# A change to a kernel

A Trainium2 kernel in raw Bass. Each change is traced through the code before it is run; then its result is given, and at the end why.

## The inputs

From the reference program:

~~~python
kernel_name = 'mk_flamingo_gated_d1_seqx_r4_3f2243'
~~~

The reference program's inputs, by name, type and shape:

~~~text
x: float32 [8, 112, 512]
ctx_2048: float32 [8, 375, 512]
g_xattn: float32 [1]
g_ffn: float32 [1]
L0_xattn_ln_w: float32 [512]
L0_xattn_ln_b: float32 [512]
L0_xattn_wq: float32 [2048, 512]
L0_xattn_wq_scale: float32 []
L0_xattn_q_in_scale: float32 [512]
L0_xattn_wqx: float32 [2048, 512]
L0_xattn_wqx_scale: float32 []
L0_xattn_qx_in_scale: float32 [512]
L0_xattn_wk: float32 [1024, 512]
L0_xattn_wk_scale: float32 []
L0_xattn_k_in_scale: float32 [512]
L0_xattn_wv: float32 [1024, 512]
L0_xattn_wv_scale: float32 []
L0_xattn_v_in_scale: float32 [512]
L0_xattn_w_kv_x: float32 [2048, 512]
L0_xattn_qln_w: float32 [128]
L0_xattn_qln_b: float32 [128]
L0_xattn_kln_w: float32 [128]
L0_xattn_kln_b: float32 [128]
L0_xattn_qxln_w: float32 [128]
L0_xattn_qxln_b: float32 [128]
L0_xattn_kxln_w: float32 [128]
L0_xattn_kxln_b: float32 [128]
L0_xattn_wproj: float32 [512, 4096]
L0_xattn_proj_w_scale: float32 []
L0_xattn_proj_in_scale: float32 []
L0_xattn_proj_smooth: float32 [4096]
L0_ffn_Wr: float32 [512, 8]
L0_ffn_Wg: float32 [8, 512, 512]
L0_ffn_Wu: float32 [8, 512, 512]
L0_ffn_Wd: float32 [8, 512, 512]
~~~

## The kernel

This version passes the check below. Parts that the changes do not touch are left out, as marked.

~~~python
from contextlib import ExitStack
import concourse.bass as bass
from concourse import mybir
F32 = mybir.dt.float32
F32R = mybir.dt.float32r
BF16 = mybir.dt.bfloat16
U16 = mybir.dt.uint16
U32 = mybir.dt.uint32
ALU = mybir.AluOpType
ACT = mybir.ActivationFunctionType
AX = mybir.AxisListType.X
P = 128
B, T, D = 8, 112, 512
TC, NC = 375, 3
CT = TC // NC
KB = D // P
NH, G, HD = 16, 8, 128
HPG = NH // G
GP = 4
HP = NH // GP
NT = B * T
EX, FF = 8, 512
FB = FF // P
HALF = NT // 2
TJ = NT // P
# ... lines 26 to 29 left out
FP8_MAX = 448.0
TINY, UP = (127 - 6) << 7, (4 << 7) + (1 << 6)
CQ, CQX, CK, CKX, CVX, CV = 0, 512, 1024, 1280, 1536, 1792
WC = 2048
USED = ((CQ, CQX), (CQX, CK), (CK, CKX), (CV, WC), (CKX, CV))
# ... lines 35 to 39 left out
def transformer_block(nc, x, ctxT, vecs, scalars, smooth, w_in, wproj, Wr, Wg, Wu, Wd, out):
    catd = nc.dram_tensor("cat_scratch", (GP * B, P, 8 * T), BF16)
    cat_w = catd.ap() if hasattr(catd, "ap") else catd
    normed = nc.dram_tensor("normed_rows", (NT, D), F32).ap()
    with ExitStack() as top:
        def sb(ctx, name, shape, dt=F32):
            return ctx.enter_context(nc.sbuf_tensor(name, shape, dt))
        def ps(ctx, name, shape, dt=F32):
            return ctx.enter_context(nc.psum_tensor(name, shape, dt))
        def sem(ctx, name):
            return ctx.enter_context(nc.semaphore(name))
        vec = sb(top, "vec", [P, NV])
        scal = sb(top, "scal", [P, 8])
        gate = sb(top, "gate", [P, 2])
        proj_scale = sb(top, "proj_scale", [P, 1])
        ident = sb(top, "ident", [P, P])
        mhalf = sb(top, "mhalf", [P, 16])
        epst = sb(top, "epst", [P, 16])
        shared = sb(top, "shared", [P, KB * WC])
# ... lines 59 to 64 stand in the diff
            wsc = sb(c, "wsc", [P, 4, KB])
# ... lines 66 to 75 stand in the diff
        self.raw = shared[:, :].rearrange("p (k n) -> p k n", k=KB)
        self.mean = sb(c, "w_mean", [P, KB, LNC // HD])
        self.in_done = [sem(c, f"w_in_done{k}") for k in range(KB)]
        self.seen = sem(c, "w_seen")
        self.sum = sem(c, "w_sum")
        self.mu = sem(c, "w_mu")
        self.cen = sem(c, "w_cen")
    def fetch(self, sp, g, k):
        sp.dma_start(self.raw[:, k, :], self.w_in[g, :, k, :]).then_inc(self.in_done[k], 16)
    def means(self, v, g, k):
        mean = self.mean[:, bass.ds(k, 1), :].rearrange("p a b -> p (a b)")
        v.wait_ge(self.in_done[k], 16 * (g + 2))
        v.wait_ge(self.cen, 4 * g + k + 1)
        v.sem_inc(self.seen, 1)
# ... lines 90 to 94 left out
    def centre(self, act, g, k, part):
        if part == 0:
# ... lines 97 to 99 left out
        for h in range(4 * part, 4 * part + 4):
            cols = self.raw[:, block_k, h * HD:(h + 1) * HD].rearrange("p a b -> p (a b)")
            mean = self.mean[:, block_k, h:h + 1].rearrange("p a b -> p (a b)")
            if h < CKX // HD:
                n = 0 if h < CQX // HD else 1 if h < CK // HD else 2
# ... lines 105 to 107 left out
        if part == 2:
            cols = self.raw[:, block_k, CV:WC].rearrange("p a b -> p (a b)")
            act.activation(cols, cols, ACT.Copy, scale=self.wsc[:, 3, block_k]).then_inc(self.cen, 1)
class SplitWeights:
# ... lines 112 to 122 left out
    def slot(self, half, e, n):
        at = (e + 1) % 2 * KB
        return flat(half[n][:, at:at + KB, :])
    def low(self, v, e, n):
        v.wait_ge(self.h_done[n], e + 1)
        v.tensor_tensor(self.slot(self.lo, e, n), flat(self.raw[n][:, :, :]),
                        self.slot(self.hi, e, n).bitcast(F32), ALU.subtract).then_inc(self.l_done[n], 1)
class Results:
    def __init__(self, c, sb, sem, catd):
        self.catd = catd
        self.held = sb(c, "results", [P, 4 * 8 * T], BF16)
# ... lines 134 to 147 left out
    def rounded(self, v, t):
# ... lines 149 to 153 left out
        v.tensor_tensor(self.cat[:, :], y[:, :], self.e[:, :], ALU.subtract).then_inc(self.ct_done, 1)
# ... lines 155 to 157 left out
def normed_rows(shared):
    return shared[:, KB * WC - TJ * D:].rearrange("p (j d) -> p j d", j=TJ)
def normed_channels(shared):
    return shared[:, 0:KB * NT].rearrange("p (k n) -> p k n", k=KB)
def flat(ap):
    return ap.rearrange("p a b -> p (a b)")
def cat_tile(shared):
    return shared[:, 4 * D:4 * D + B * 4 * T].bitcast(BF16).rearrange("p (b n) -> p b n", b=B)
def lin(pos):
    return B * pos[0] + pos[1]
def before(pos):
    g, u = pos
    return (g, u - 1) if u > 0 else (g - 1, B - 1)
def tile_before(pos):
    g, u = pos
    return (g, u - 1) if u > 0 else (g - 1, TJ - 1)
def has_tile(pos):
    return pos[1] < TJ
def turn_of(pos, j):
    return (j + 3) % 6 if pos == FIRST else j
def pj_no(pos, j):
    return PJ0 + 46 * pos[0] + 6 * pos[1] + turn_of(pos, j) + 1 - (0 if has_tile(pos) else 2)
def st_no(pos, j):
    return ST0 + 45 * pos[0] + 6 * pos[1] + turn_of(pos, j) + 1 - (0 if has_tile(pos) else 3)
def rd_no(pos, j):
    return 3 * TJ * pos[0] + 3 * pos[1] + j + 1
def tr_no(pos, n):
    return TR0 + 77 * pos[0] + 10 * pos[1] + n + 1 - (0 if has_tile(pos) else 3)
# ... lines 186 to 194 stand in the diff
    smg = sb(c, "smg", [P, 8])
    c_raw = sb(c, "c_raw", [P, NC, KB, CT])
    c_hi = sb(c, "c_hi", [P, NC, KB, CT], F32R)
    c_lo = sb(c, "c_lo", [P, NC, KB, CT], F32R)
    xqs = sb(c, "xqs", [P, 4, KB, P], F32R)
    nq = sb(c, "nq", [P, 512])
    nqx = sb(c, "nqx", [P, 512])
    nk = sb(c, "nk", [P, 256])
    nkx = sb(c, "nkx", [P, NC, 256])
    val = sb(c, "val", [P, 2, 256])
    sq = sb(c, "sq", [P, 2, 512])
    sqx = sb(c, "sqx", [P, 2 * HD], BF16)
    re = sb(c, "re", [P, 4, 2, P], BF16)
# ... lines 208 to 214 left out
    smr = sb(c, "smr", [P, GP, 8])
# ... lines 216 to 218 left out
    valx = work[:, at:at + 2 * NC * 256].rearrange("p (a k n) -> p a k n", a=2, k=NC)
    at += 2 * NC * 256
    pcrossT = work[:, at:at + NC * HP * T].rearrange("p (k h t) -> p k h t", k=NC, h=HP)
    xs = work[:, 0:TJ * D].rearrange("p (j d) -> p j d", j=TJ)
    ss = sb(c, "ss", [P, 16])
    va = sb(c, "va", [P, 16])
    rs = sb(c, "rs", [P, 16])
    qT = sb(c, "qT", [P, 2, HP, T])
    qxT = sb(c, "qxT", [P, 2, HP, T])
    kT = sb(c, "kT", [P, 2, 2, T])
    kxT = sb(c, "kxT", [P, 2, TC])
    nmax = sb(c, "nmax", [P, 8])
    lsum = sb(c, "lsum", [P, 8])
# ... lines 232 to 238 stand in the diff
    p_cross = bank[:, 5:7, :]
    p_out = bank[:, 7, :]
    pt = bank[:, :, :].rearrange("p (k a) n -> p k (a n)", k=KB)
    vec_in = sem(c, "vec_in")
    x_in = [sem(c, f"x_in{j}") for j in range(TJ)]
    const_done = sem(c, "const_done")
    pool_self = sem(c, "pool_self")
    bn_done = sem(c, "bn_done0")
    ag_done = sem(c, "ag_done0")
    stat_done = sem(c, "stat_done")
    rstd_pow = sem(c, "rstd_pow0")
    rstd_done = sem(c, "rstd_done")
    normed = sem(c, "normed")
# ... lines 252 to 265 left out
    pj_rdy = sem(c, "pj_rdy")
    pj_done = sem(c, "pj_done")
    rd_done = sem(c, "rd_done")
    va_done = sem(c, "va_done")
    rs_done = sem(c, "rs_done")
    ln_done = sem(c, "ln_done")
    tr_rdy = sem(c, "tr_rdy")
    t_done = sem(c, "t_done")
    pt_done = sem(c, "pt_done")
    ss_rdy = sem(c, "ss_rdy")
    ms_done = sem(c, "ms_done")
    es_done = sem(c, "es_done")
    ns_done = sem(c, "ns_done")
    sx_rdy = sem(c, "sx_rdy")
    mx_done = sem(c, "mx_done")
# ... lines 281 to 286 stand in the diff
    def passes(eng, step):
        step(FIRST, None, 0, "first", None)
        for gp in range(GP - 1):
            for u in range(1, B):
                k = u - 2 if 2 <= u < 2 + KB else None
                step((gp, u), (gp, u - 1), gp + 1, {TJ - 1: "queries", B - 1: "keys"}.get(u), k)
            step((gp + 1, 0), (gp, B - 1), gp + 1, "new", None)
# ... lines 294 to 299 stand in the diff
        return p_self if g == 1 and t[1] >= B - 2 and (t[1] < B - 1 or t[0] == GP - 1) else p_out
    def own_columns(eng, k):
        eng.wait_ge(weights.mu, k + 1)
        for n, (lo, hi) in enumerate(USED[:3]):
            heads = w_raw[:, k, lo:hi].rearrange("p (h d) -> p h d", d=HD)
            mean = weights.mean[:, k, lo // HD:hi // HD].unsqueeze(2).to_broadcast([P, (hi - lo) // HD, HD])
            eng.scalar_tensor_tensor(out=heads, in0=heads, scalar=weights.wsc[:, n, k:k + 1], in1=mean,
                                     op0=ALU.mult, op1=ALU.add)
        cols = w_raw[:, k, CV:WC]
        eng.tensor_scalar(cols, cols, weights.wsc[:, 3, k:k + 1], None, ALU.mult).then_inc(w_cen, 1)
    def split_low(eng, n):
        lo, hi = USED[n]
        return eng.tensor_tensor(w_lo[:, :, lo:hi], w_raw[:, :, lo:hi], w_hi[:, :, lo:hi].bitcast(F32), ALU.subtract)
    @block.sync
    def _(sp):
        def load_w(gp):
# ... lines 316 to 318 left out
            for k in range(KB):
                weights.fetch(sp, gp, k)
# ... lines 321 to 332 left out
        sp.dma_start(w_raw[:, :, CKX:CV], weights.w_in[0, :, :, CKX:CV]).then_inc(wx_in, 16)
        for k in range(NC):
            load_c(0, 0, k)
        for k in range(KB):
            sp.dma_start(w_raw[:, k, 0:CKX], weights.w_in[0, :, k, 0:CKX]).then_inc(weights.in_done[k], 16)
            sp.dma_start(w_raw[:, k, CV:WC], weights.w_in[0, :, k, CV:WC]).then_inc(weights.in_done[k], 16)
        for gp in range(GP):
            s0 = gp * B
            for b in range(2):
                for k in range(NC if s0 + b > 0 else 0):
                    load_c(s0 + b, b, k)
                if gp > 0:
                    results.store(sp, s0 + b - 2)
            if gp + 1 < GP:
                load_w(gp + 1)
            else:
                for n in range(len(USED)):
                    sp.wait_ge(wl_done[n], GP)
                    sp.wait_ge(wh_done[n], GP)
                for n in range(4):
                    sp.dma_start(shared[:, n * D:(n + 1) * D], wproj[0, n]).then_inc(wp_load[n], 16)
                sp.wait_ge(cat_out, 16 * (B + 1))
                sp.dma_start(cat_tile(shared), catd[0:B].rearrange("b p n -> p b n")
                             ).then_inc(cat_load[0], 16)
            with sp.Fori(2, B) as b:
                for k in range(NC):
                    load_c(s0 + b, b, k)
                results.store(sp, s0 + b - 2)
    @block.gpsimd
    def _(pool):
        pool.sem_inc(cl_done, 3)
        pool.memset(ident[:, :], 0.0).then_inc(pool_self, 1)
        pool.memset(mhalf[:, :], -0.5).then_inc(pool_self, 1)
        pool.memset(epst[:, :], EPS).then_inc(pool_self, 1)
        pool.wait_ge(pool_self, 3)
        pool.affine_select(out=ident[:, :], in_=ident[:, :], compare_op=ALU.not_equal, fill=1.0,
                           base=0, pattern=[[-1, P]], channel_multiplier=1).then_inc(const_done, 1)
        for j in range(TJ):
            one = slice(j, j + 1)
            pool.wait_ge(stat_done, j + 1)
            pool.tensor_tensor(root[:, one], mv[:, j, 1:2], mhalf[:, 0:1], ALU.pow).then_inc(rstd_pow, 1)
# ... lines 374 to 377 left out
        def rstd(s, j):
# ... lines 379 to 381 left out
            else:
                pool.wait_ge(pj_done, pj_no(s, j))
            pool.tensor_tensor(va[0:rows, lo:hi], ss[0:rows, lo:hi], epst[0:rows, lo:hi],
# ... lines 385 to 388 left out
            elif s is not FIRST:
                pool.wait_ge(ln_done, st_no(tile_before(s), j))
            pool.tensor_tensor(rs[0:rows, lo:hi], va[0:rows, lo:hi], mhalf[0:rows, lo:hi],
                               ALU.pow).then_inc(rs_done, 1)
        def c_low(s, k):
            pool.wait_ge(ch_done, 3 * (lin(s) + 1) + k + 1)
            pool.wait_ge(pj_rdy, pj_no(before(s), 3 + k))
            pool.tensor_tensor(flat(c_lo[:, k, :, :]), flat(c_raw[:, k, :, :]),
                               flat(c_hi[:, k, :, :]).bitcast(F32), ALU.subtract).then_inc(cl_done, 1)
        def step(s, t, g, change, k):
            if s is None:
# ... lines 400 to 405 left out
            elif has_tile(s):
# ... lines 407 to 411 left out
                if s[1] == TJ - 1:
                    c_low((s[0], B - 1), 0)
# ... lines 414 to 422 left out
    def _(act):
        act.sem_inc(weights.cen, 4)
        act.sem_inc(ch_done, 3)
        act.sem_inc(pj_done, PJ0)
# ... lines 427 to 429 left out
        def w_high(g, n, change):
            if change != "first":
                u, j = ((TJ - 1, 0), (TJ - 1, 1), (TJ - 1, 2), (B - 1, 2), (B - 1, 5))[n]
                act.wait_ge(pj_rdy, pj_no((g - 1, u), j))
# ... lines 434 to 438 left out
            act.activation(w_hi[:, :, lo:hi], w_raw[:, :, lo:hi], ACT.Copy).then_inc(wh_done[n], 1)
        def c_high(s, k):
            act.wait_ge(c_in_done[k], 16 * (lin(s) + 1))
            act.wait_ge(pj_rdy, pj_no(before(s), 3 + k))
            act.activation(flat(c_hi[:, k, :, :]), flat(c_raw[:, k, :, :]), ACT.Copy).then_inc(ch_done, 1)
        def squares(s, j, n):
# ... lines 445 to 450 left out
            act.activation(sq[:, j % 2, 0:n], p_proj[:, j % 2, 0:n], ACT.Square,
                           scale=float(HD) ** -0.5).then_inc(pj_done, 1)
        def summed_squares(s, j):
            act.wait_ge(va_done, st_no(before(s), j))
            act.wait_ge(pj_done, pj_no(s, j) - 1)
            rows, lo, hi = STAT[j]
            kept = sqx if j >= 3 else sq[:, j % 2, :]
            for h in range(hi - lo):
                part = slice(h * HD, (h + 1) * HD)
                last = act.activation(kept[0:rows, part], p_proj[0:rows, j % 2, part], ACT.Square,
                                      scale=float(HD) ** -0.5, accum_out=ss[0:rows, lo + h:lo + h + 1])
            last.then_inc(pj_done, 1)
        def take(s, j):
            bank, par = p_proj[:, j % 2, :], s[1] % 2
            act.wait_ge(pj_rdy, pj_no(s, j))
            if j >= 3:
                act.wait_ge(tr_rdy, tr_no(before(s), 4))
            elif has_tile(s) and s is not FIRST:
                act.wait_ge(tr_rdy, tr_no(tile_before(s), j))
            if j < 2:
                act.activation((nq, nqx)[j][:, :], bank, ACT.Copy)
                squares(s, j, 512)
            elif j == 2:
                act.wait_ge(ou_rdy, 2 * lin(s))
                own = act.activation(val[0:T, par, :], bank[0:T, 256:512], ACT.Copy)
                if has_tile(s):
                    act.activation(nk[:, :], bank[:, 0:256], ACT.Copy)
                    squares(s, j, 256)
                else:
                    own.then_inc(pj_done, 1)
            else:
                act.activation(nkx[0:CT, j - 3, :], bank[0:CT, 0:256], ACT.Copy)
                act.activation(valx[0:CT, par, j - 3, :], bank[0:CT, 256:512], ACT.Copy)
# ... lines 484 to 517 left out
        def scaled_inputs(k):
            for n in range(4):
                last = act.activation(xq[:, n, k, :], pt[:, k, 0:NT], ACT.Identity, bias=xof[:, n, k:k + 1],
                                      scale=xsc[:, n, k:k + 1])
            last.then_inc(y_done, 1)
        def last_step(s, t, g, change):
            turned(t, 0)
            turned(t, 1)
            take(s, 2)
            turned(t, 2)
            c_high(s, 1)
            if change == "keys": w_high(g, 2, change)
            turned(t, 3)
            exp_self(t)
            exp_cross(t, 0)
            exp_cross(t, 1)
            c_high(s, 2)
            turned(t, 4)
            take(s, 3)
            if change == "keys": w_high(g, 3, change)
            take(s, 4)
# ... lines 539 to 544 stand in the diff
            if A and not has_tile(s):
                return last_step(s, t, g, change)
            if change == "new": w_high(g, 4, change)
            if Qt: turned(t, 0)
            if A: take(s, 0)
            if Qt: turned(t, 1)
            if Qt: turned(t, 2)
            if A: c_high(s, 0)
            if Q: turned(t, 3)
            if not A and Q: turned(t, 4)
            if A: take(s, 1)
            if A: c_high(s, 1)
            if Q: exp_self(t)
            if Q: exp_cross(t, 0)
# ... lines 559 to 565 left out
            if k is not None: weights.centre(act, g, k, 0)
            if change == "queries": w_high(g, 0, change)
            if A: take(s, 4)
            if k is not None: weights.centre(act, g, k, 1)
            if k is not None: weights.centre(act, g, k, 2)
            if change == "queries": w_high(g, 1, change)
            if A and s[1] == TJ - 1: c_high((s[0], B - 1), 0)
# ... lines 573 to 592 left out
        act.activation(gate[:, :], scal[:, S_GX:S_GF + 1], ACT.Tanh).then_inc(scal_done, 1)
        for j in range(TJ):
            act.wait_ge(rstd_done, j + 1)
            act.activation(xs[:, j, :], xs[:, j, :], ACT.Identity, bias=shift[:, j:j + 1],
                           scale=root[:, j:j + 1]).then_inc(normed, 1)
# ... lines 598 to 600 left out
    def _(pe):
        pe.sem_inc(pj_rdy, PJ0)
# ... lines 603 to 606 left out
        def of_tokens(out, n, rows, lo, w, g, *blocks):
            if g is not None:
                for block in blocks: pe.wait_ge(wh_done[block], g + 1)
            for i in range(2 * KB):
                k = i % KB
                if g is not None and i == KB:
                    for block in blocks: pe.wait_ge(wl_done[block], g + 1)
                m = pe.matmul(out, xqs[:, n, k, 0:rows], (w_hi, w_lo)[i // KB][:, k, lo:lo + w],
                              start=(i == 0), stop=(i == 2 * KB - 1))
            return m
        def project(s, j, g=None):
            pe.wait_ge(pj_done, pj_no(s, j) - (1 if j == 0 and s == (0, 1) else 2))
            bank = p_proj[:, j % 2, :]
# ... lines 620 to 623 left out
            if j < 2:
                m = of_tokens(bank, j, P, (CQ, CQX)[j], 512, g, j)
            elif j == 2:
                if has_tile(s):
                    of_tokens(bank[:, 0:256], 2, P, CK, 256, g, 2)
                m = of_tokens(bank[0:T, 256:512], 3, T, CV, 256, g, 3)
            else:
                ch = j - 3
                if g is not None and ch == 0: pe.wait_ge(wh_done[4], g + 1)
                pe.wait_ge(ch_done, 3 * (lin(s) + 1) + ch + 1)
                for i in range(3 * KB):
                    k = i % KB
                    a, w = ((c_hi, w_hi), (c_lo, w_hi), (c_hi, w_lo))[i // KB]
                    if i == KB: pe.wait_ge(cl_done, 3 * (lin(s) + 1) + ch + 1)
                    if i == 2 * KB and g is not None and ch == 0: pe.wait_ge(wl_done[4], g + 1)
                    m = pe.matmul(bank[0:CT, :], a[:, ch, k, :], w[:, k, CKX:CV],
                                  start=(i == 0), stop=(i == 3 * KB - 1))
            m.then_inc(pj_rdy, 1)
# ... lines 642 to 652 left out
        def turn(t, n):
            pe.wait_ge(ln_done, st_no(t, (0, 1, 2, 5, 5)[n]))
            bank_free(t, n)
            if n < 3:
                src = (nq, nqx, nk)[n]
                for h in range((4, 4, 2)[n]):
                    m = pe.transpose(turn_bank(n)[:, h * P:(h + 1) * P], src[:, h * P:(h + 1) * P], ident[:, :])
            else:
                for k in range(NC):
                    m = pe.transpose(turn_bank(n)[:, k * CT:(k + 1) * CT],
                                     nkx[0:CT, k, (n - 3) * P:(n - 2) * P], ident[0:CT, 0:CT])
# ... lines 664 to 678 left out
        def turn_self(t):
            pe.wait_ge(ns_done, lin(t) + 2)
            for h in range(HP):
                m = pe.transpose(p_self[0:T, h * T:(h + 1) * T], pself[0:T, h, :], ident[0:T, 0:T])
            m.then_inc(tr_rdy, 1)
        def turn_cross(t, h):
            pe.wait_ge(nx_done, 4 * (lin(t) + 1) + h + 1)
            bank_free(t, 6 + h)
            for k in range(NC):
                m = pe.transpose(p_tr[0:CT, 1 - h % 2, k * T:(k + 1) * T], pcross[0:T, h, k * CT:(k + 1) * CT],
                                 ident[0:T, 0:T])
            m.then_inc(tr_rdy, 1)
        def outputs(t, g):
            par = t[1] % 2
            pe.wait_ge(pt_done, 5 * (lin(t) + 1) + (3, 5)[g])
            pe.wait_ge(pj_done, pj_no(t, 2 if t == FIRST else 5))
            out = out_bank(t, g)
            if out is p_out:
                pe.wait_ge(ya_done, 2 * (lin(t) + 1) + g)
            else:
                pe.wait_ge(pt_done, 5 * (lin(t) + 1) + 1)
            pe.matmul(out[:, 0:HPG * T], val[0:T, par, g * P:(g + 1) * P],
                      flat(pselfT[0:T, HPG * g:HPG * (g + 1), :]), start=True, stop=True)
            for k in range(NC):
                m = pe.matmul(out[:, HPG * T:2 * HPG * T], valx[0:CT, par, k, g * P:(g + 1) * P],
# ... lines 704 to 709 stand in the diff
            project(s, 2)
            turn(t, 2)
            project(s, 3)
            turn(t, 3)
            score_self(t)
            score_cross(t, 0)
            score_cross(t, 1)
            turn(t, 4)
            project(s, 4)
            turn_self(t)
            turn_cross(t, 0)
            score_cross(t, 2)
            turn_cross(t, 1)
# ... lines 723 to 728 left out
        def step(s, t, g, change, k):
            A, Q = s is not None, t is not None
# ... lines 731 to 737 left out
            if change != "new":
                g = None
            if A: project(s, 0, g)
            if Qt: turn(t, 0)
            if Qt: turn(t, 1)
            if A: project(s, 1, g)
            if Qt: turn(t, 2)
            if Q: turn(t, 3)
            if not A: turn(t, 4)
            if not A: score_self(t)
            if A: project(s, 2, g)
            if A and Q: score_self(t)
            if Q: score_cross(t, 0)
# ... lines 751 to 756 stand in the diff
            if Q: turn_cross(t, 1)
# ... lines 758 to 767 stand in the diff
            for k in range(KB):
                m = pe.transpose(pt[:, k, j * P:(j + 1) * P], xs[:, j, k * P:(k + 1) * P], ident[:, :])
            m.then_inc(tr_done, 1)
        passes(pe, step)
    @block.vector
    def _(v):
        v.sem_inc(ln_done, ST0)
        v.sem_inc(pt_done, 5)
        v.sem_inc(ms_done, 1)
        v.sem_inc(ns_done, 1)
        v.sem_inc(mx_done, 4)
        v.sem_inc(nx_done, 4)
        v.sem_inc(ya_done, 2)
        CH = 3
        def smooth_of(g):
            v.wait_ge(ya_done, 2 * B * g + 2)
            v.tensor_copy(smg[:, :], smi[:, bass.ds(g, 1), :].rearrange("p a b -> p (a b)"))
# ... lines 785 to 787 left out
        def w_low_half(g, n, half):
            v.wait_ge(wh_done[n], g + 1)
            (lo, hi), ks = USED[n], slice(2 * half, 2 * half + 2)
            last = v.tensor_tensor(w_lo[:, ks, lo:hi], w_raw[:, ks, lo:hi], w_hi[:, ks, lo:hi].bitcast(F32),
                                   ALU.subtract)
            if half == 1:
# ... lines 794 to 816 left out
        def other_columns():
            heads = w_raw[:, :, CKX:CKX + 2 * HD].rearrange("p k (h d) -> p k h d", d=HD)
            mean = weights.mean[:, :, CKX // HD:CKX // HD + 2]
# ... lines 820 to 823 left out
        def scales_of_weights():
            wsc, wmul = weights.wsc, weights.wmul
# ... lines 826 to 829 left out
            for n, (lo, hi) in enumerate(((0, 4), (4, 8), (8, 10))):
# ... lines 831 to 833 left out
        def constants():
            link(v.reciprocal(smi[:, :, :], smr[:, :, :]))
# ... lines 836 to 838 left out
            link(v.tensor_tensor(proj_scale[:, :], scal[:, S_PIN:S_PIN + 1], scal[:, S_PW:S_PW + 1], ALU.mult))
            v.wait_ge(scal_done, 1)
            link(v.tensor_tensor(proj_scale[:, :], proj_scale[:, :], gate[:, 0:1], ALU.mult))
        def own_means(k):
            mean = weights.mean[:, k, 0:CKX // HD]
            v.wait_ge(weights.in_done[k], 32)
            v.tensor_reduce(mean, w_raw[:, k, 0:CKX].rearrange("p (h d) -> p h d", d=HD),
                            AX, ALU.add).then_inc(weights.sum, 1)
            v.wait_ge(weights.sum, k + 1)
            v.tensor_tensor(mean, mean, weights.wmul[:, k, 0:CKX // HD], ALU.mult).then_inc(weights.mu, 1)
        def rounding(u, half, first, last):
            y = xq[:, :, 2 * half:2 * half + 2, u * P:(u + 1) * P]
            e = re[:, :, :, :]
            v.wait_ge(y_done, 2 * half + 2)
            for n in range(first, last + 1):
                v.wait_ge(rq, 8 * u + 4 * half + n)
# ... lines 855 to 858 left out
                else:
                    ins = v.tensor_tensor(y, y, e, (ALU.add, ALU.subtract)[n - 2])
                ins.then_inc(rq, 1)
        def inputs(s):
# ... lines 863 to 865 left out
            v.wait_ge(pj_rdy, pj_no(before(s), 2))
            if has_tile(s):
                for n in range(3):
                    v.tensor_scalar(xqs[:, n, :, :], xq[:, n, :, u * P:(u + 1) * P], FP8_MAX, -FP8_MAX,
                                    ALU.min, ALU.max)
            v.tensor_scalar(xqs[:, 3, :, 0:T], xq[:, 3, :, u * T:(u + 1) * T], FP8_MAX, -FP8_MAX,
                            ALU.min, ALU.max).then_inc(xqs_done, 1)
        def sums(s, j):
            rows, lo, hi = STAT[j]
            v.wait_ge(pj_done, pj_no(s, j))
            if s is not FIRST:
# ... lines 877 to 911 left out
        def take_self(t):
            v.wait_ge(tr_rdy, tr_no(t, 5))
            v.wait_ge(ou_rdy, 2 * lin(t) + 2)
            v.tensor_copy(flat(pselfT[0:T, :, :]), p_self[0:T, 0:HP * T]).then_inc(pt_done, 1)
        def take_cross(t, h):
            v.wait_ge(tr_rdy, tr_no(t, 6 + h))
            v.wait_ge(ou_rdy, 2 * lin(t) + 2)
            v.tensor_copy(pcrossT[0:CT, :, h, :],
                          p_tr[0:CT, 1 - h % 2, 0:NC * T].rearrange("p (k t) -> p k t", k=NC)).then_inc(pt_done, 1)
        def smoothed(t, g):
            v.wait_ge(ou_rdy, 2 * (lin(t) + 1) + g + 1)
            if lin(t) > 1:
                v.wait_ge(results.ct_done, lin(t) - 1)
            v.tensor_tensor(results.y[lin(t) % 2][:, g * 4 * T:(g + 1) * 4 * T].rearrange("p (a t) -> p a t", t=T),
# ... lines 926 to 931 stand in the diff
            max_cross(t, 0)
            max_cross(t, 1)
            if change == "keys": results.rounded(v, lin(before(t)))
            norm_self(t)
            norm_cross(t, 0)
            norm_cross(t, 1)
            take_self(t)
            take_cross(t, 0)
            max_cross(t, 2)
            take_cross(t, 1)
            max_cross(t, 3)
            scale(s, 3)
            norm_cross(t, 2)
            norm_cross(t, 3)
# ... lines 946 to 951 stand in the diff
                w_low_half(g, 1, 1)
                smoothed(t, 1)
                scale(s, 5)
                w_low(g, 2)
# ... lines 956 to 962 stand in the diff
                return last_step(s, t, g, change)
            spread = s is not None and s[0] == 0 and 1 <= s[1] < TJ - 2
            if A: sums(s, 0)
            if change == "new": w_low(g, 4)
            if change == "new": results.exponents(v, lin(before(t)))
            if Q: max_self(t)
            if Q: max_cross(t, 0)
            if Q: max_cross(t, 1)
            if spread: rounding(s[1] + 2, 0, 0, 1)
            if Q: norm_self(t)
            if Q: norm_cross(t, 0)
            if Q: norm_cross(t, 1)
            if spread: rounding(s[1] + 2, 0, 2, 2)
            if Q: take_self(t)
            if A: sums(s, 1)
            if Q: take_cross(t, 0)
            if Q: max_cross(t, 2)
# ... lines 980 to 985 stand in the diff
            if A: scale(s, 1)
            if change == "new": results.rounded(v, lin(before(t)))
            if spread: rounding(s[1] + 2, 0, 3, 3)
            if A and Q: smoothed(t, 0)
            if Q: take_cross(t, 2)
            if Q: take_cross(t, 3)
            if A: scale(s, 2)
            if Q and not A: smoothed(t, 0)
            if A: inputs((s[0], s[1] + 1))
            if A: scale(s, 3)
            if spread: rounding(s[1] + 2, 1, 0, 1)
            if Q: smoothed(t, 1)
            if A: scale(s, 4)
            if change is None and g is not None and s[1] <= KB: weights.means(v, g, s[1] - 1)
# ... lines 1000 to 1002 left out
            if Q and A: results.exponents(v, lin(t))
            if Q and A and change != "queries": results.rounded(v, lin(t))
# ... lines 1005 to 1019 left out
                smooth_of(g)
                v.sem_inc(rd_done, 3)
                for j in (3, 4, 5, 0, 1, 2):
                    scale(s, j)
                rounding(2, 0, 0, 3)
                rounding(2, 1, 0, 3)
        for j in range(TJ):
            statistics(j)
        scales_of_inputs()
        scales_of_weights()
        other_columns()
        own_means(0)
        own_means(1)
        own_means(2)
# ... lines 1034 to 1040 stand in the diff
    CH = 2 * TJ
    LP = 4
    wr = sb(c, "wr", [P, KB, EX])
    x1 = sb(c, "x1", [P, TJ, D])
    ffn = SplitWeights(c, sb, sem)
    hi, lo, l_done = ffn.hi, ffn.lo, ffn.l_done
    w_raw = shared[:, 0:4 * D].rearrange("p (r d) -> p r d", r=4)
    odd = sb(c, "p_cat", [P, B * NB * T], BF16)
    cat = (cat_tile(shared), odd[:, :].rearrange("p (b n) -> p b n", b=B))
    xs = normed_rows(shared)
    xT = normed_channels(shared)
    st = sb(c, "st1", [P, TJ, 6])
# ... lines 1053 to 1060 stand in the diff
        if i < TI - 1:
            return ((p_h, slice(0, FF)),)
        return ((p_h, slice(0, FF // 2)), (p_x, slice(FF // 2, FF)))
    def catr(m):
        return flat((hi, lo)[m // 2 % 2][2][:, 0:KB, :])[:, m % 2 * NT:(m % 2 + 1) * NT]
    top = sb(c, "top", [P, TJ, EX])
    pr = sb(c, "pr", [P, TJ, EX])
    m1 = sb(c, "m1", [P, TJ])
    idx = sb(c, "idx", [P, TJ, EX], U32)
    idf = sb(c, "idf", [P, TJ, 2])
    one_hot = sb(c, "one_hot", [P, 2, TJ, EX])
    chosen = sb(c, "chosen", [P, TJ, EX], BF16)
    full = sb(c, "full", [P, EX, TJ])
    n_tiles = sb(c, "n_tiles", [P, EX])
# ... lines 1075 to 1104 left out
    def in_odd(at, n, dt):
        return odd[:, at:at + n] if dt is BF16 else odd[:, at:at + 2 * n].bitcast(dt)
    y = in_odd(0, 2 * D, F32).rearrange("p (r d) -> p r d", r=2)
    lane_hot = in_odd(4 * D, CH * P, BF16).rearrange("p (n l) -> p n l", n=CH)
    at = 4 * D + CH * P
# ... lines 1110 to 1116 left out
    xr = shared[:, 0:3 * D].rearrange("p (r d) -> p r d", r=3)
    xh = sb(c, "xh", [P, 2, D], F32R)
    xl = sb(c, "xl", [P, 2, D], F32R)
    sg, up_out, hf = (results.held[:, 2 * k * FF:2 * (k + 1) * FF].bitcast(F32) for k in range(3))
    hh = sb(c, "hh", [P, D], F32R)
    hl = sb(c, "hl", [P, D], F32R)
    p_count, p_rank, pg, pu, pd, p_x, p_h = (acc[:, j, :] for j in range(TJ))
    p_where = p_row[:, 0:2 * TI]
    p_share = p_row[:, 64:64 + 3 * TI]
# ... lines 1126 to 1181 left out
    def _(sp):
        def load_cat(i, r):
            sp.dma_start(cat[r], catd[(2 * i + r) * B:(2 * i + r + 1) * B].rearrange("b p n -> p b n")
                         ).then_inc(cat_load[r], 16)
        def load_w(m):
            sp.wait_ge(hi_done, m - 3)
            sp.wait_ge(lo_done, m - 3)
            sp.dma_start(w_raw[:, m % 4, :], wproj[m // NB, m % NB]).then_inc(w_load[m % 4], 16)
        load_cat(0, 1)
        for m in range(4, M):
            if m in (N, N + NB):
                r = (m - N) // NB
                sp.wait_ge(cr_done, NB * (r + 1))
                if r == 1:
                    sp.wait_ge(results.stored, 16 * (GP * B + 1))
                load_cat(1, r)
            load_w(m)
            if m in (5, 7):
                results.store(sp, GP * B - 2 + (m - 5) // 2)
# ... lines 1201 to 1208 left out
        normed_b = normed.rearrange("(j p) d -> p j d", p=P)
# ... lines 1210 to 1219 left out
    def _(pool):
# ... lines 1221 to 1243 left out
        pool.tensor_scalar(minus[:, :], ident[:, :], -1.0, None, ALU.mult).then_inc(const_done, 1)
# ... lines 1245 to 1247 left out
        pool.memset(tri[:, :], 1.0 / D).then_inc(const_done, 1)
        for j in range(TJ):
            one = slice(j, j + 1)
            pool.wait_ge(stat_done, j + 1)
            pool.tensor_tensor(rstd[:, one], mv[:, j, 1:2], mhalf[:, 0:1], ALU.pow).then_inc(rstd_pow, 1)
            pool.wait_ge(rstd_pow, j + 1)
            pool.tensor_tensor(shift[:, one], mv[:, j, 0:1], rstd[:, one], ALU.mult).then_inc(rstd_done, 1)
        def gather(i):
            if i >= 3:
                pool.wait_ge(tx_rdy, i - 2)
            pool.indirect_dma_start(
                out=xr[:, i % 3, :], out_offset=None, in_=normed[:, :],
# ... lines 1260 to 1275 left out
        pool.wait_ge(cr_done, M)
# ... lines 1277 to 1294 left out
    def _(act):
        def weights_high(m):
            act.wait_ge(w_load[m % 4], 16 * (m // 4 + 1))
            if m >= 8:
                act.wait_ge(mm_done, m - 7)
            act.activation(w_half(hi, m), w_raw[:, m % 4, :], ACT.Copy).then_inc(hi_done, 1)
        def first_expert_high(n):
            act.wait_ge(ffn.load[n], 16)
            act.activation(ffn.slot(hi, 0, n), flat(ffn.raw[n][:, :, :]), ACT.Copy).then_inc(ffn.h_done[n], 1)
        for m in range(M):
# ... lines 1305 to 1311 left out
        def channels(j):
            act.wait_ge(tr_done, j + 1)
            act.activation(xT[:, :, j * P:(j + 1) * P], acc[:, j, :].rearrange("p (k t) -> p k t", k=KB),
                           ACT.Copy).then_inc(xT_done, 1)
        act.wait_ge(lo_done, M)
# ... lines 1317 to 1323 left out
        def rows_high(i):
# ... lines 1325 to 1327 left out
            act.activation(xh[:, i % 2, :], p_x[:, :], ACT.Copy).then_inc(xh_done, 1)
        def rows_low(i):
            act.wait_ge(sx_rdy, i + 1)
            act.activation(xl[:, i % 2, :], p_x[:, :], ACT.Copy).then_inc(xl_done, 1)
# ... lines 1332 to 1336 left out
        def upward(i):
# ... lines 1338 to 1340 left out
            act.activation(up_out[:, :], pu[:, :], ACT.Copy).then_inc(up_done, 1)
        def inner_high(i):
# ... lines 1343 to 1345 left out
            for bank, cols in inner_banks(i):
                act.activation(hh[:, cols], bank[:, cols], ACT.Copy).then_inc(hh_done, 1)
        def inner_low(i):
            for n, (bank, cols) in enumerate(inner_banks(i)):
# ... lines 1350 to 1352 left out
                act.activation(hl[:, cols], bank[:, cols], ACT.Copy).then_inc(hl_done, 1)
        def result(i):
# ... lines 1355 to 1359 left out
            act.activation(y[:, i % 2, :], (pd if i < TI - 1 else pg)[:, :], ACT.Copy, scale=gate_of[:, 0, i:i + 1]).then_inc(y_done, 1)
# ... lines 1361 to 1368 left out
                rows_high(i + 1)
                rows_low(i + 1)
            if 1 <= i < TI - 1:
                result(i - 1)
            inner_high(i)
        inner_low(TI - 1)
        result(TI - 2)
        result(TI - 1)
    @block.tensor
    def _(pe):
        def ready(m):
            pe.wait_ge(hi_done, m + 1)
            pe.wait_ge(lo_done, m + 1)
            pe.wait_ge(cr_done, m + 1)
# ... lines 1383 to 1389 stand in the diff
            pe.wait_ge(const_done, 5)
            pe.wait_ge(wr_in, 16)
            for k in range(KB):
                mm = pe.matmul(p_row[:, 0:EX], tri[:, :], wr[:, k, :], start=(k == 0), stop=(k == KB - 1))
# ... lines 1394 to 1400 stand in the diff
                router_means()
        def last_blocks(j):
            for m in range(M - LB, M):
                if j == 0:
                    ready(m)
                mm = block_of(m, j)
            mm.then_inc(acc_done, 1)
        def turn_sums(j):
            pe.wait_ge(x1_done, j + 1)
            for k in range(KB):
                t = pe.transpose(acc[:, j, k * P:(k + 1) * P], x1[:, j, k * P:(k + 1) * P], ident[:, :])
            t.then_inc(tr_done, 1)
        def logits(j):
            pe.wait_ge(xT_done, j + 1)
            for k in range(KB):
                mm = pe.matmul(acc[:, j, 0:EX], xT[:, k, j * P:(j + 1) * P], wr[:, k, :],
# ... lines 1417 to 1435 left out
        pe.matmul(ranks[:, 0:last, :], tri_bf[:, :], chosen[:, 0:last, :], start=True, stop=False,
                  skip_group_check=True)
        for j in range(last - 1):
            pe.matmul(ranks[:, j + 1:last, :], ones_bf[:, :],
                      chosen[:, j, :].unsqueeze(1).to_broadcast([P, last - 1 - j, EX]),
                      start=False, stop=(j == last - 2), skip_group_check=True)
        for j in range(last):
            pe.matmul(ranks[:, last, :], ones_bf[:, :], chosen[:, j, :], start=(j == 0), stop=False,
                      skip_group_check=True)
        pe.wait_ge(chosen_done, TJ)
        pe.matmul(p_count[:, 0:EX], ones_bf[:, :], chosen[:, last, :], start=False, stop=True)
        pe.matmul(ranks[:, last, :], tri_bf[:, :], chosen[:, last, :], start=False, stop=True,
                  skip_group_check=True).then_inc(rank_rdy, 1)
# ... lines 1449 to 1458 left out
        def turn_rows(i):
# ... lines 1460 to 1462 left out
            for k in range(KB):
                mm = pe.matmul(p_x[:, k * P:(k + 1) * P], xr[:, i % 3, k * P:(k + 1) * P], ident[:, :],
                               start=(k == 0), stop=False, is_transpose=True, skip_group_check=True)
            mm.then_inc(tx_rdy, 1)
        def rest_of_rows(i):
            pe.wait_ge(xh_done, i + 1)
            pe.matmul(p_x[:, :], minus[:, :], xh[:, i % 2, :], start=False, stop=True,
                      skip_group_check=True).then_inc(sx_rdy, 1)
        def turn_inner(i):
# ... lines 1472 to 1475 left out
            for k in range(FB):
                bank = banks[k * len(banks) // FB][0]
                mm = pe.matmul(bank[:, k * P:(k + 1) * P], hf[:, k * P:(k + 1) * P], ident[:, :],
                               start=(k * len(banks) % FB == 0), stop=False, is_transpose=True,
                               skip_group_check=True)
            mm.then_inc(th_rdy, 1)
        def rest_of_inner(i):
            for n, (bank, cols) in enumerate(inner_banks(i)):
                pe.wait_ge(hh_done, i + 1 + n)
                pe.matmul(bank[:, cols], minus[:, :], hh[:, cols], start=False, stop=True,
                          skip_group_check=True).then_inc(sh_rdy, 1)
        def products(bank, a_hi, a_lo, n, at, ks):
            for k in ks:
                for m in range(3):
                    a, w = ((a_hi, hi), (a_hi, lo), (a_lo, hi))[m]
                    mm = pe.matmul(bank[:, :], a[:, k * P:(k + 1) * P],
# ... lines 1492 to 1537 left out
    def _(v):
# ... lines 1539 to 1543 left out
        def weights_low(m):
            r = m // NB % 2
            v.wait_ge(cat_load[r], 16 * (m // N + 1))
            if m >= 4:
                v.wait_ge(mm_done, m - 3)
            v.tensor_scalar(catr(m).rearrange("p (b t) -> p b t", b=B),
                          cat[r][:, :, m % NB * T:(m % NB + 1) * T], FP8_MAX, -FP8_MAX,
                            ALU.min, ALU.max).then_inc(cr_done, 1)
            v.wait_ge(hi_done, m + 1)
            v.tensor_tensor(w_half(lo, m), w_raw[:, m % 4, :], w_half(hi, m).bitcast(F32),
                            ALU.subtract).then_inc(lo_done, 1)
        for m in range(M):
            if m in (2, 4):
                results.exponents(v, GP * B - 2 + (m - 2) // 2)
                results.rounded(v, GP * B - 2 + (m - 2) // 2)
# ... lines 1559 to 1561 left out
        def residual(j):
            v.wait_ge(acc_done, j + 1)
            v.scalar_tensor_tensor(out=x1[:, j, :], in0=acc[:, j, :], scalar=proj_scale[:, 0:1],
# ... lines 1565 to 1573 left out
        def route(j):
            v.wait_ge(lg_rdy, j + 1)
            lp = acc[:, j, 0:EX]
            link(v.max(top[:, j, :], lp))
            link(v.max_index(idx[:, j, :], top[:, j, :], lp))
# ... lines 1579 to 1583 left out
        def centre_logits():
            link(v.tensor_tensor(pr[:, :, :], top[:, :, :], top[:, :, 0:1].to_broadcast([P, TJ, EX]),
                                 ALU.subtract))
# ... lines 1587 to 1589 left out
        def centre_router():
            v.wait_ge(wr_mean, 1)
            v.tensor_tensor(wr[:, :, :], wr[:, :, :], p_row[:, 0:EX].unsqueeze(1).to_broadcast([P, KB, EX]),
                            ALU.subtract).then_inc(wr_cen, 1)
# ... lines 1594 to 1639 left out
        def gates():
# ... lines 1641 to 1647 left out
            link(v.tensor_scalar(m1[:, :], m1[:, :], gate[:, 1:2], None, ALU.mult))
# ... lines 1649 to 1651 left out
            for k in range(3):
                link(v.tensor_copy(g_part[:, k, :], g_rest[:, k, :]))
                if k < 2:
                    link(v.tensor_tensor(g_rest[:, k + 1, :], g_rest[:, k, :], g_part[:, k, :], ALU.subtract))
# ... lines 1656 to 1664 left out
        def split(e, n, done):
            v.wait_ge(ffn.load[n], 16 * (e + 1))
            if done is not None:
# ... lines 1668 to 1682 left out
        v.wait_ge(cr_done, M)
# ... lines 1684 to 1697 left out
def kernel(**inputs):
# ... lines 1699 to 1715 left out
    w_in = np.concatenate([w.reshape(GP, n, KB, P).transpose(0, 3, 2, 1) for w, n in parts], axis=3)
    order = (1, 2, 0, 3)
    wproj = a[L + "wproj"].T.reshape(2, GP, 2, HPG, P, D).transpose(*order, 4, 5).reshape(GP, 8, P, D)
    smooth = a[L + "proj_smooth"].reshape(2, GP, 2, HPG, P).transpose(*order, 4).reshape(GP, 8, P)
    ctxT = a["ctx_2048"].reshape(B, NC, CT, KB, P).transpose(0, 1, 4, 3, 2)
# ... lines 1721 to 1731 left out
    o = nc.dram_tensor("out_0", (B, T, D), F32, kind="ExternalOutput").ap()
    transformer_block(nc, *args, o)
    r = run_bass_kernel_spmd(nc, [feed], core_ids=[0])
    return r.results[0]["out_0"]
~~~

## The check

Each version is built for the chip and then run in the instruction-level simulator with its race detector on. The run must end, and the outputs must be finite and agree with the reference within bounds. A version can fail by a data race, a semaphore race, a deadlock, NaN or inf, wrong values, a read of memory that it has not written, or a refusal by the build. The simulator fills memory that was never written with NaN and refuses most reads of bytes that still belong to an earlier tile.

## Change 1, to the kernel above

~~~diff
--- before.py
+++ after.py
@@ -59,6 +59,7 @@
         wp_load = [sem(top, f"wp_load{r}") for r in range(4)]
         cat_load = [sem(top, f"cat_load{r}") for r in range(2)]
         results = Results(top, sb, sem, cat_w)
+        bank = ps(top, "bank", [P, 8, 512])
         with ExitStack() as c:
             xq = sb(c, "xq", [P, 4, KB, NT], BF16)
             smi = sb(c, "smi", [P, GP, 8])
@@ -66,10 +67,11 @@
             wmul = sb(c, "wmul", [P, KB, LNC // HD])
             weights = CentredWeights(c, sb, sem, w_in, shared, wsc, wmul)
             attention(nc, c, sb, ps, sem, x, vecs, scalars, smooth, ctxT, wproj, cat_w, vec, scal, gate,
-                      proj_scale, ident, mhalf, epst, xq, smi, weights, shared, wp_load, cat_load, results)
+                      proj_scale, ident, mhalf, epst, xq, smi, weights, shared, wp_load, cat_load, results,
+                      bank)
         with ExitStack() as c:
             projected_experts(nc, c, sb, ps, sem, x, wproj, cat_w, (Wg, Wu, Wd), Wr, ident, mhalf, proj_scale,
-                              gate, shared, wp_load, cat_load, results, normed, out)
+                              gate, shared, wp_load, cat_load, results, bank, normed, out)
 class CentredWeights:
     def __init__(self, c, sb, sem, w_in, shared, wsc, wmul):
         self.w_in, self.wsc, self.wmul = w_in, wsc, wmul
@@ -186,9 +188,10 @@
 def td_no(pos, n):
     return TD0 + 37 * pos[0] + 5 * pos[1] + n + 1 - (0 if has_tile(pos) else 3)
 PJ0, ST0, TR0, TD0 = 6, 6, 10, 5
+M0, J0 = 4, 2
 FIRST = (0, 0)
 def attention(nc, c, sb, ps, sem, x, vecs, scalars, smooth, ctxT, wproj, catd, vec, scal, gate,
-              proj_scale, ident, mhalf, epst, xq, smi, weights, shared, wp_load, cat_load, results):
+              proj_scale, ident, mhalf, epst, xq, smi, weights, shared, wp_load, cat_load, results, bank):
     w_raw, w_cen = weights.raw, weights.cen
     w_hi = sb(c, "w_hi", [P, KB, WC], F32R)
     w_lo = sb(c, "w_lo", [P, KB, WC], F32R)
@@ -232,7 +235,6 @@
     linv = sb(c, "linv", [P, 8])
     pself = sb(c, "pself", [P, HP, T])
     pselfT = sb(c, "pselfT", [P, HP, T])
-    bank = ps(c, "bank", [P, 8, 512])
     p_proj = bank[:, 0:2, :]
     p_tr = bank[:, 2:4, :]
     p_self = bank[:, 4, :]
@@ -281,6 +283,9 @@
     ex_done = sem(c, "ex_done")
     nx_done = sem(c, "nx_done")
     ou_rdy = sem(c, "ou_rdy")
+    first_high = sem(c, "first_high")
+    first_cat = sem(c, "first_cat")
+    first_low = sem(c, "first_low")
     ya_done, cat_out = results.ya_done, results.stored
     dv = sem(c, "dve_chain1")
     block = c.enter_context(nc.Block())
@@ -294,6 +299,8 @@
         for u in range(1, B):
             step((GP - 1, u), (GP - 1, u - 1), None, None, None)
         step(None, (GP - 1, B - 1), None, None, None)
+    def first_cat_of(n):
+        return w_hi[:, n, CQX:CQX + 3 * T]
     def turn_bank(n):
         return p_cross[:, 1, :] if n == 3 else p_tr[:, {0: 0, 1: 1, 2: 0, 4: 1}[n], :]
     def out_bank(t, g):
@@ -539,6 +546,11 @@
             exp_cross(t, 2)
             exp_cross(t, 3)
             take(s, 5)
+            if g is None:
+                for n in range(M0):
+                    act.wait_ge(wp_load[n], 16)
+                    act.wait_ge(pj_rdy, pj_no((GP - 1, TJ - 1), 1))
+                    act.activation(w_hi[:, n, CQ:CQX], shared[:, n * D:(n + 1) * D], ACT.Copy).then_inc(first_high, 1)
         def step(s, t, g, change, k):
             A, Q = s is not None and change != "first", t is not None
             Qt = Q and has_tile(t)
@@ -704,6 +716,14 @@
                               flat(pcrossT[0:CT, k, HPG * g:HPG * (g + 1), :]),
                               start=(k == 0), stop=(k == NC - 1))
             m.then_inc(ou_rdy, 1)
+        def first_blocks(n):
+            pe.wait_ge(pj_done, pj_no((GP - 1, B - 1), 5))
+            pe.wait_ge(first_cat, n + 1)
+            pe.wait_ge(first_low, n + 1)
+            for j in range(J0):
+                for part, half in enumerate((w_hi, w_lo)):
+                    pe.matmul(bank[:, j, :], first_cat_of(n)[:, j * P:(j + 1) * P], half[:, n, CQ:CQX],
+                              start=(n == 0 and part == 0), stop=False, skip_group_check=True)
         def last_step(s, t):
             turn(t, 0)
             turn(t, 1)
@@ -751,6 +771,8 @@
             if Q: score_cross(t, 1)
             if A and Q: turn(t, 4)
             if A: project(s, 3, g)
+            if s is None: first_blocks(0)
+            if s is None: first_blocks(1)
             if Q: turn_self(t)
             if Q: turn_cross(t, 0)
             if Q: score_cross(t, 2)
@@ -758,10 +780,12 @@
             if Q: score_cross(t, 3)
             if A: project(s, 4)
             if Q: outputs(t, 0)
+            if s is None: first_blocks(2)
             if Q: turn_cross(t, 2)
             if Q: turn_cross(t, 3)
             if A: project(s, 5)
             if Q: outputs(t, 1)
+            if s is None: first_blocks(3)
         pe.wait_ge(const_done, 1)
         for j in range(TJ):
             pe.wait_ge(normed, j + 1)
@@ -926,6 +950,16 @@
                             out_bank(t, g)[:, 0:4 * T].rearrange("p (a t) -> p a t", t=T),
                             smg[:, 4 * g:4 * g + 4].unsqueeze(2).to_broadcast([P, 4, T]),
                             ALU.mult).then_inc(ya_done, 1)
+        def first_results(n):
+            v.wait_ge(pj_rdy, pj_no((GP - 1, TJ - 1), 1))
+            v.wait_ge(cat_load[0], 16)
+            v.tensor_scalar(first_cat_of(n).rearrange("p (b t) -> p b t", t=T),
+                            cat_tile(shared)[:, 0:3, n * T:(n + 1) * T], FP8_MAX, -FP8_MAX,
+                            ALU.min, ALU.max).then_inc(first_cat, 1)
+        def first_weights_low(n):
+            v.wait_ge(first_high, n + 1)
+            v.tensor_tensor(w_lo[:, n, CQ:CQX], shared[:, n * D:(n + 1) * D], w_hi[:, n, CQ:CQX].bitcast(F32),
+                            ALU.subtract).then_inc(first_low, 1)
         def last_step(s, t, g, change):
             if change == "keys": w_low_half(g, 1, 0)
             max_self(t)
@@ -946,6 +980,9 @@
             take_cross(t, 2)
             take_cross(t, 3)
             if change == "keys": inputs((s[0] + 1, 0))
+            if g is None:
+                for n in range(M0):
+                    first_results(n)
             smoothed(t, 0)
             scale(s, 4)
             if change == "keys":
@@ -956,7 +993,9 @@
                 w_low(g, 3)
             else:
                 scale(s, 5)
+                first_weights_low(0)
                 smoothed(t, 1)
+                first_weights_low(1)
         def step(s, t, g, change, k):
             A, Q = s is not None and change != "first", t is not None
             if A and not has_tile(s):
@@ -980,6 +1019,8 @@
             if A: scale(s, 0)
             if Q: take_cross(t, 1)
             if Q: max_cross(t, 3)
+            if s is None: first_weights_low(2)
+            if s is None: first_weights_low(3)
             if A: sums(s, 2)
             if Q: norm_cross(t, 2)
             if Q: norm_cross(t, 3)
@@ -1034,7 +1075,7 @@
         passes(v, step)
 STAT = ((P, 0, 4), (P, 4, 8), (P, 8, 10), (CT, 10, 12), (CT, 12, 14), (CT, 14, 16))
 def projected_experts(nc, c, sb, ps, sem, x, wproj, catd, W, Wr, ident, mhalf, proj_scale, gate,
-                      shared, w_load, cat_load, results, normed, out):
+                      shared, w_load, cat_load, results, bank, normed, out):
     NB, LB = 8, 4
     N = 2 * NB
     M = N * GP // 2
@@ -1053,8 +1094,8 @@
     mv = sb(c, "mv1", [P, TJ, 2])
     rstd = sb(c, "rstd1", [P, TJ])
     shift = sb(c, "shift", [P, TJ])
-    acc = ps(c, "p_acc", [P, TJ, D])
-    p_row = ps(c, "p_row", [P, 512])
+    acc = bank[:, 0:TJ, :]
+    p_row = bank[:, TJ, :]
     def w_half(half, m):
         return half[m // KB % 2][:, m % KB, :]
     def inner_banks(i):
@@ -1383,7 +1424,7 @@
         def block_of(m, j):
             for part, half in enumerate((hi, lo)):
                 mm = pe.matmul(acc[:, j, :], catr(m)[:, j * P:(j + 1) * P], w_half(half, m),
-                               start=(m == 0 and part == 0), stop=(m == M - 1 and part == 1),
+                               start=(m == 0 and part == 0 and j >= J0), stop=(m == M - 1 and part == 1),
                                skip_group_check=True)
             return mm
         def router_means():
@@ -1394,7 +1435,7 @@
             mm.then_inc(wr_mean, 1)
         for m in range(M - LB):
             ready(m)
-            for j in range(TJ):
+            for j in range(J0 if m < M0 else 0, TJ):
                 mm = block_of(m, j)
             mm.then_inc(mm_done, 1)
             if m == N:
~~~

### Trace

1. The hunks in order.
   - `bank` (8 PSUM banks) moves from `attention` to the outer stack and is passed to both phases.
   - `M0, J0 = 4, 2` are added.
   - Semaphores `first_high`, `first_cat`, `first_low` are added.
   - `first_cat_of(n)` is `w_hi[:, n, 512:848]`.
   - ACT `last_step`, when `g is None`, writes `w_hi[:, n, 0:512]` from `shared`.
   - PE `first_blocks(n)` writes banks 0 and 1, called four times where `s is None`.
   - DVE gets `first_results` and `first_weights_low`, the latter writing `w_lo[:, n, 0:512]`.
   - Phase two: `acc = bank[:, 0:7, :]`, `p_row = bank[:, 7, :]`. The start flag is limited to `j >= J0`, and j starts at 2 for m < 4.

2. PSUM space. One tensor of 8 x 512 fp32 fills all 8 banks. TJ = 896/128 = 7, so `acc` takes banks 0 to 6 and `p_row` bank 7. The old `p_acc` and `p_row` allocations are both removed, so nothing printed asks for a ninth bank.

3. How often does the new ACT and DVE code run? `last_step` needs `not has_tile(s)`, so u = 7. For gp 0, 1, 2, g is gp+1. Only step((3,7),(3,6),None,...) has g None. That gives four increments on each of the three semaphores. `s is None` occurs once, with t = (3,7).

4. Are the weights and cat rows loaded in time? SP at gp = 3 issues `load_c` for b = 0 and 1, waits `wl_done`/`wh_done` at GP, loads `wproj[0, n]` into `shared[:, n*D:(n+1)*D]`, waits `cat_out` at 16*9, and loads the cat tile. All of this precedes its loop over b = 2..7. The context of u = 7 therefore comes after these DMAs have been issued. ACT waits `wp_load[n]` at 16 and DVE waits `cat_load[0]` at 16. The Trainium skill's DMA page says the full 16 means all data landed, and each of these semaphores has had just one transfer by then: phase two loads into them only later. Reads of `shared` are covered.

5. May `w_hi` and `w_lo` be overwritten? Columns 0:512 are read by project j = 0 and 512:1024 by j = 1. The last such step is (3,6), because (3,7) starts at j = 2. The wait is pj_no((3,6),1) = 6+138+36+1+1 = 182. PE increments `pj_rdy` on the last matmul of each projection, and the skill's TensorE page says matmuls complete in program order. So 182 covers both blocks. ACT has this wait, and DVE has it in `first_results`. For `w_lo`, DVE waits `first_high >= n+1`, behind ACT's same wait, and its own earlier `first_results` wait covers it as well. Columns CKX to WC, still used by (3,7), are not touched: 848 < 1280.

6. Are banks 0 and 1 free? PE waits `pj_done` at pj_no((3,7),5) = 6+138+42+5+1-2 = 190. The total is 6 + 4*(7*6+4) = 190, so it is reached, and by the last take. Past the opening step, `project` itself reuses these banks on `pj_done` alone. In the drained step the printed turns use banks 3, 4 and 6, outputs use 7 or 4, and cross turns use 2 and 3. The score functions lie in lines left out; `p_self` and `p_cross` are banks 4 to 6. No printed access meets banks 0 and 1.

7. Deadlock? PE order in the last step: score_cross(t,1), blocks 0 and 1, turn_self, turn_cross 0, score_cross 2, turn_cross 1, score_cross 3, outputs 0, block 2, turn_cross 2 and 3, outputs 1, block 3.
   - Blocks 0 and 1 need `first_low` 1 and 2, which DVE produces in `last_step`. The first follows scale(s,5). The second follows smoothed(t,1), which needs outputs of t = (3,6), on PE before the drained step.
   - `first_high` follows take(s,5) on ACT and needs nothing from the drained step.
   - Blocks 2 and 3 need `first_low` 3 and 4, issued after max_cross(t,3). That needs score_cross(t,3), earlier on PE than block 2. DVE does not wait on any first block.
   - All four `first_cat` increments come before smoothed(t,0) in `last_step`.
   No cycle appears.

8. Operands. Out `bank[:, j, :]` is 512 fp32, one bank. The stationary operand is F32R [P,128], with j*128..(j+1)*128 reaching 256, inside 336 columns. The moving operand is F32R [P,512]. DVE reads three batches of BF16, `[:, 0:3, n*T:(n+1)*T]`, in shape 3 x 112, and the output is rearranged the same way. For n = 3 the columns are 336:448 of 896. `first_weights_low` and the ACT copy use equal 512-column shapes in SBUF.

9. Values. Phase two's m < 4 uses wproj[0, m], cat[0] columns m*T, the same clip, and products hi then lo. `first_blocks` does the same for tokens 0 to 255. Each of j = 0 and 1 therefore gets n = 0..3 once, and m = 4..31 afterwards: `range(J0 if m < M0 else 0, TJ)`. Nothing is counted twice or missed.

10. Written bits. The n = 0, part 0 matmul has start True for each j over 128 partitions and 512 columns. The skill's PSUM page says that clears the bank's bits and then sets those written; later matmuls without the flag add. Phase two no longer starts banks 0 and 1: `m == 0 and part == 0 and j >= J0`. Does anything write these banks between? `router_means` writes bank 7. The other banks' starts clear only their own bank. The partial sums survive, because `bank` lives in the outer stack.

11. Phase boundary. The matmuls of block 3 carry no increment. They read `w_hi` and `w_lo`, whose SBUF is handed to phase-two tensors, which DMA, ACT or DVE may write. PE itself stays in order, but other engines rely on the end of the first `nc.Block()`. Before, outputs(t,1) ended PE's stream with `ou_rdy`, which DVE waited on. Whether the block exit drains PE is not printed, so this stays a risk, not a fault shown. Bank 0 and 1 readers in phase two wait on `acc_done` from later PE matmuls.

12. `mm_done` for m < 4 still comes after a matmul of j = 6, so the reuse waits in ACT and DVE keep their counts. Each new semaphore has one incrementing engine, issuing in order. Three more semaphores are small growth; the total cannot be formed.

13. Weighing. Waits, counts, shapes, bank starts and sums agree. The riskiest new access is block 3 reading `w_hi` and `w_lo` at the end of the phase; for overwriting inside the phase the closing line is ACT's and DVE's wait for `pj_rdy` at 182. What remains open is the undrained block exit, which would show as a data race. The forecast is a pass.

Verdict before the run: it passes the check (chance of passing: 77 in 100).

### Result

The version passed the check. It also gave the right result on a Trainium2 chip.

## Why change 1 passed

A near version deadlocked:

~~~text
DeadlockException: Deadlock detected!
simulate(): machine quiescent with 26 timeline(s) still parked — deadlock:
  core 0 I-10065: parked on SemWait { wait: SyncWait { sync_type: semaphore, id: 176, ant_name: Some("first_high"), wait_mode: sem_ge_imm, wait_value: Some(3), wait_reg: None }, receive_overhead_ns: 7 }
  core 0 I-1683: parked on SemWait { wait: SyncWait { sync_type: semaphore, id: 158, ant_name: Some("pj_rdy"), wait_mode: sem_ge_imm, wait_value: Some(7), wait_reg: None }, receive_overhead_ns: 4 }
[cut]
~~~

From that version to this one:

~~~diff
--- before.py
+++ after.py
@@ -772,6 +772,6 @@
             if A and Q: turn(t, 4)
             if A: project(s, 3, g)
-            if not A: first_blocks(0)
-            if not A: first_blocks(1)
+            if s is None: first_blocks(0)
+            if s is None: first_blocks(1)
             if Q: turn_self(t)
             if Q: turn_cross(t, 0)
@@ -781,10 +781,10 @@
             if A: project(s, 4)
             if Q: outputs(t, 0)
-            if not A: first_blocks(2)
+            if s is None: first_blocks(2)
             if Q: turn_cross(t, 2)
             if Q: turn_cross(t, 3)
             if A: project(s, 5)
             if Q: outputs(t, 1)
-            if not A: first_blocks(3)
+            if s is None: first_blocks(3)
         pe.wait_ge(const_done, 1)
         for j in range(TJ):
@@ -1020,6 +1020,6 @@
             if Q: take_cross(t, 1)
             if Q: max_cross(t, 3)
-            if not A: first_weights_low(2)
-            if not A: first_weights_low(3)
+            if s is None: first_weights_low(2)
+            if s is None: first_weights_low(3)
             if A: sums(s, 2)
             if Q: norm_cross(t, 2)
~~~

The easiest place to break was the guard on the two `first_weights_low` calls put into DVE's `step`. On DVE, `A = s is not None and change != "first"`, so A is false in two steps: the drained one, `step(None, (GP - 1, B - 1), ...)`, and the opening one, `step(FIRST, None, 0, "first", None)`. `if s is None: first_weights_low(2)` picks out only the drained step.

The near version wrote `if not A:`. DVE then reached `v.wait_ge(first_high, n + 1)` with n = 2, a wait for 3, in the opening step. `first_high` is incremented only by ACT in `last_step` when `g is None`, that is at (3,7). The message shows this: I-10065 is parked on `first_high`, value 3. I-1683 waits for `pj_rdy` at 7, and pj_no(FIRST, 3) = 6 + 0 + 1 = 7. The first projection was therefore never signalled. The waiter is likely ACT's `take`, and the link from DVE's stall to that projection lies in lines left out.

On PE, `A` is `s is not None` alone, so changing the guard there alters nothing in the printed `step`. ACT's four increments follow `take(s, 5)` of (3,7) and wait on no first block, so the drained step's waits for 3 and 4 are met. The rule comes from the code, and the message confirms it.

The trace in hindsight. Step 3 decided it: "`s is None` occurs once". Step 7 then placed `first_low` 3 and 4 after `max_cross(t, 3)` in the drained step and found that ACT's increments need nothing from that step. Neither noticed that DVE's `A` is also false in the opening step, the near version's trap.

Step 3 is false in one place: "That gives four increments on each of the three semaphores", said of `last_step`. It gives four on `first_high` and `first_cat` but two on `first_low`; the other two come in the drained step, as step 7 has it.

The numbers 182, 190 and 336 recount correctly. Steps 6 and 7 rest partly on left-out score functions and on PE's outputs call in `last_step`. Step 11's doubt about the block exit is settled for the simulator by the race-free pass; one right chip result proves no ordering there.

To carry over. When work for a drained pipeline step is added under an existing flag, evaluate that flag on each engine for the opening step as well, and check that every semaphore it waits on can already be incremented there.
